# A change to a kernel

A Trainium2 kernel in raw Bass. Each change is traced through the code before it is run; then its result is given, and at the end why.

## The inputs

The reference program's inputs, by name, type and shape:

~~~text
x: float32 [8, 128, 128]
ctx_1024: float32 [8, 77, 128]
mask_1x1xSxS2_bk1: bool [1, 1, 128, 77]
L0_attn_ln_gamma: float32 [128]
L0_attn_ln_beta: float32 [128]
L0_attn_w_qkv: float32 [128, 384]
L0_attn_b_qkv: float32 [384]
L0_attn_w_out: float32 [128, 128]
L0_attn_b_out: float32 [128]
L0_xattn_Wq: float32 [128, 128]
L0_xattn_Wkv: float32 [128, 256]
L0_xattn_Wp: float32 [128, 128]
L0_xattn_bp: float32 [128]
L0_xattn_ln_g: float32 [8]
L0_xattn_ln_b: float32 [8]
L0_ffn_gate_w: float32 [8, 128]
L0_ffn_down_w: float32 [8, 64, 128]
L0_ffn_down_b: float32 [8, 64]
L0_ffn_up_w: float32 [8, 128, 64]
L0_ffn_up_b: float32 [8, 128]
L1_attn_ln_w: float32 [128]
L1_attn_ln_b: float32 [128]
L1_attn_r_w1: float32 [128, 64]
L1_attn_r_b1: float32 [64]
L1_attn_r_w2: float32 [64, 1]
L1_attn_r_b2: float32 [1]
L1_attn_Wq: float32 [128, 128]
L1_attn_bq: float32 [128]
L1_attn_Wk: float32 [128, 128]
L1_attn_bk: float32 [128]
L1_attn_Wv: float32 [128, 128]
L1_attn_bv: float32 [128]
L1_attn_Wo: float32 [128, 128]
L1_attn_bo: float32 [128]
L1_attn_in_w: float32 [128, 512]
L1_attn_conv_w: float32 [256, 4]
L1_attn_conv_b: float32 [256]
L1_attn_xproj_w: float32 [256, 40]
L1_attn_dt_w: float32 [8, 256]
L1_attn_dt_b: float32 [256]
L1_attn_A_log: float32 [256, 16]
L1_attn_Dp: float32 [256]
L1_attn_out_w: float32 [256, 128]
L1_xattn_W_q: float32 [128, 128]
L1_xattn_W_k: float32 [128, 128]
L1_xattn_W_v: float32 [128, 128]
L1_xattn_W_o: float32 [128, 128]
L1_ffn_gate_w: float32 [128, 8]
L1_ffn_Wg: float32 [8, 128, 256]
L1_ffn_Wu: float32 [8, 128, 256]
L1_ffn_Wd: float32 [8, 256, 128]
~~~

## The kernel

This version passes the check below. Parts that the changes do not touch are left out, as marked.

~~~python
from contextlib import ExitStack
import math
import numpy as np
import concourse.bass as bass
from concourse import mybir
F32 = mybir.dt.float32
BF16 = mybir.dt.bfloat16
U8 = mybir.dt.uint8
ALU = mybir.AluOpType
ACT = mybir.ActivationFunctionType
AX = mybir.AxisListType
B, T, D = 8, 128, 128
H, HD = 16, 8
G = 4
J = H // G
# ... lines 16 to 18 left out
HB = B // 2
E0, BN = 8, 64
KSEL = T // 4
TS = T - KSEL
DC, DS, DTR = 4, 16, 8
DIN = 2 * D
NH = DIN // 128
# ... lines 26 to 29 left out
class Ring:
    def __init__(self, banks, full, copied, jobs):
        self.banks, self.full, self.copied, self.jobs = banks, full, copied, jobs
        self.index = {name: n for n, name in enumerate(jobs)}
        self.filled = self.emptied = 0
    def fill(self, pe, name):
        n, size = self.filled, len(self.banks)
        assert self.jobs[n] == name, (self.jobs[n], name)
        if n >= size:
            pe.wait_ge(self.copied, n - size + 1)
        self.filled += 1
        return self.banks[n % size]
    def take(self, reader, name):
        n = self.emptied
        assert self.jobs[n] == name, (self.jobs[n], name)
        reader.wait_ge(self.full, n + 1)
        self.emptied += 1
        return self.banks[n % len(self.banks)]
    def wait_copied(self, eng, *names):
        eng.wait_ge(self.copied, max(self.index[n] for n in names) + 1)
    def drain(self, pe):
        if self.filled:
            pe.wait_ge(self.copied, self.filled)
# ... lines 53 to 59 left out
class Attention:
    def __init__(self, sem, name, nk, scale, kM, V, Wo, XB, Xout, masked=False):
        self.nk, self.scale, self.kM, self.V = nk, scale, kM, V
        self.Wo, self.XB, self.Xout, self.masked = Wo, XB, Xout, masked
# ... lines 64 to 78 left out
        self.residual_ready = sem(f"{name}_residual_ready")
        self.stats_ready = sem(f"{name}_stats_ready")
        self.var_ready = sem(f"{name}_var_ready")
        self.eps_ready = sem(f"{name}_eps_ready")
        self.rstd_ready = sem(f"{name}_rstd_ready")
# ... lines 84 to 94 stand in the diff
            + ["cumU", "va", "BC.0", "BC.1", "dposA.0", "dposA.1", "dposS.0", "dposS.1", "dl.0", "dl.1", "logits6"])
def build(nc, a, out):
    ctx = ExitStack()
    with ctx:
        _build(nc, ctx, a, out)
def _build(nc, ctx, a, out):
    def sb(name, shape, dt=F32):
        return ctx.enter_context(nc.sbuf_tensor(name, shape, dt))
    def sem(name):
        return ctx.enter_context(nc.semaphore(name))
    PS = ctx.enter_context(nc.psum_tensor("PS", [128, 8, 512], F32))
    ident = sb("ident", [128, 128])
    identb = sb("identb", [128, 128], BF16)
    before = sb("before", [128, 128])
    after = sb("after", [128, 128])
    colnum = sb("colnum", [128, 128])
    slot_base = sb("slot_base", [128, 1])
    groupmask = sb("groupmask", [128, G])
    headmask = sb("headmask", [128, J])
# ... lines 114 to 123 left out
    gbrow2 = sb("gbrow2", [128, 2, HD])
    dmask = sb("dmask", [128, HD])
    gbpick = sb("gbpick", [128, 2, HD])
# ... lines 127 to 133 left out
    gate3 = sb("gate3", [E0, D]); gate3T = sb("gate3T", [128, E0])
    down3 = untransposed[:, 4 * D:8 * D].rearrange("p (i n) -> p i n", i=4)
    down3T = sb("down3T", [128, 4 * 128]); downb3 = sb("downb3", [128, 4])
    up3 = untransposed[:, 8 * D:12 * D].rearrange("p (e c) -> p e c", e=E0)
    up3T = sb("up3T", [128, 4, D]); upb3 = sb("upb3", [E0, D])
    lnwb4 = sb("lnwb4", [128, 2])
    rw1 = sb("rw1", [128, D // 2]); rb1 = sb("rb1", [D // 2, 1]); rw2 = sb("rw2", [D // 2, 1]); rb2 = sb("rb2", [128, 1])
    Wqkvo4 = sb("Wqkvo4", [128, 4, D]); bqk4 = sb("bqk4", [128, 2]); bv4 = sb("bv4", [128, D])
# ... lines 142 to 147 stand in the diff
    gate6 = sb("gate6", [128, E1])
    X = [sb(f"X{i}", [128, B, D]) for i in range(2)]
    XH = sb("XH", [128, B, D])
    XB = sb("XB", [128, B, D])
    xT = sb("xT", [128, B, T])
    ctxT = sb("ctxT", [128, B, NC])
    qT = sb("qT", [128, B, T])
    qG = sb("qG", [128, 2, G, T])
    big = sb("big", [128, J * B * T + B * H * VW])
    kM1 = big[:, 0:J * B * T].rearrange("p (j b t) -> p j b t", j=J, b=B)
    V1 = big[:, J * B * T:].rearrange("p (b h w) -> p b h w", b=B, h=H)
    kM2 = sb("kM2", [128, J, B, NC]); V2full = sb("V2", [128, B * H * VW]); V2 = V2full[0:NC].rearrange("p (b h w) -> p b h w", b=B, h=H)
    kM5 = sb("kM5", [128, J, B, NC]); V5 = sb("V5", [NC, B, H, VW])
    mb1 = sb("mb1", [128, J]); sc2 = sb("sc2", [128, J]); sh2 = sb("sh2", [128, J]); mb4 = sb("mb4", [128, J])
    qc = sb("qc", [128, B, D]); sq = sb("sq", [128, B, D])
    hss = sb("hss", [128, B * H]); hvar = sb("hvar", [128, B * H]); hr0 = sb("hr0", [128, B * H]); hr1 = sb("hr1", [128, B * H])
    wmean = sb("wmean", [128, 2, H])
    Eb = sb("Eb", [128, 3, J, 128]); PT = sb("PT", [128, 3, J, 128]); mx = sb("mx", [128, 3, J])
    outT = sb("outT", [128, G, 128]); rs = sb("rs", [128, 2, H]); oN = sb("oN", [128, 2, D]); oNT = sb("oNT", [128, 2, D])
    R = sb("R", [128, B, D]); st = sb("st", [128, B, 6]); mv = sb("mv", [128, B, 2]); ve = sb("ve", [128, B]); rstd = sb("rstd", [128, B])
    ld = {k: sem(f"loaded_{k}") for k in ("x0", "x1", "a1", "ctx", "l2", "l5", "l3", "l4", "ssm", "g6", "bc4")}
# ... lines 169 to 171 left out
    aring = Ring([0, 1, 2, 3], sem("act_bank_full"), sem("act_bank_copied"), ACT_JOBS)
    dring = Ring([4, 5, 6, 7], sem("dve_bank_full"), sem("dve_bank_copied"), DVE_JOBS)
# ... lines 174 to 176 left out
    def event(name):
        if name not in ev:
            ev[name] = sem(name)
        return ev[name]
    at1 = Attention(sem, "at1", T, 1 / math.sqrt(HD), kM1, V1, Wo1[:], XB, X[1])
    at2 = Attention(sem, "at2", NC, math.sqrt(HD), kM2, V2, Wp2[:], XB, X[0])
    at5 = Attention(sem, "at5", NC, 1 / math.sqrt(HD), kM5, V5, W5T[:, 3, :], X[0], X[1], masked=True)
# ... lines 184 to 226 left out
    def loaded(eng, *keys):
        for k in keys:
            eng.wait_ge(ld[k], need[k])
# ... lines 230 to 233 left out
    W768 = B * TS
    du = untransposed[:].rearrange("p (h n) -> p h n", h=NH)
    xc = V2full[:, 0:NH * W768].rearrange("p (h n) -> p h n", h=NH)
    zs = V2full[:, NH * W768:2 * NH * W768].rearrange("p (h n) -> p h n", h=NH)
    delta = big[:, 0:2 * W768].rearrange("p (h n) -> p h n", h=NH)
    def spare(t):
        return t[:].rearrange("p b d -> p (b d)")[:, 0:W768]
    dA = [big[:, (2 + i) * W768:(3 + i) * W768] for i in range(2)] + [spare(X[0])]
    dBu = [big[:, (4 + i) * W768:(5 + i) * W768] for i in range(2)] + [spare(xT)]
    hst = [big[:, (6 + i) * W768:(7 + i) * W768] for i in range(2)] + [spare(sq)]
    hC = [big[:, (8 + i) * W768:(9 + i) * W768] for i in range(2)] + [spare(XB), spare(ctxN)]
    NDA, NDB, NHS, NHC = len(dA), len(dBu), len(hst), len(hC)
    kM2flat = kM2[:].rearrange("p j b n -> p (j b n)")
    Bsb = [kM2flat[:, i * W768:(i + 1) * W768] for i in range(2)]
    Csb = [kM2flat[:, 2 * W768:3 * W768], spare(XH)]
    sp_abs = big[:, 2 * W768:4 * W768].rearrange("p (h n) -> p h n", h=NH)
    sp_exp = big[:, 4 * W768:6 * W768].rearrange("p (h n) -> p h n", h=NH)
    sp_log = big[:, 6 * W768:8 * W768].rearrange("p (h n) -> p h n", h=NH)
    sp_relu = big[:, 8 * W768:10 * W768].rearrange("p (h n) -> p h n", h=NH)
    PADT = DC - 1 + T
    xpT = sb("xpT", [128, B, PADT])
    hrT = big[0:D // 2, 2 * B * T:3 * B * T].rearrange("p (b t) -> p b t", b=B)
    Srow = big[:, 0:B * T].rearrange("p (b t) -> p b t", b=B)
    scol = sb("scol", [128, B]); gt = big[:, B * T:2 * B * T].rearrange("p (b t) -> p b t", b=B); eq = V2full[:, 2 * NH * W768:2 * NH * W768 + B * T].rearrange("p (b t) -> p b t", b=B)
    rank = sb("rank", [128, B]); sel = sb("sel", [128, B]); unsel = sb("unsel", [128, B]); cumU = sb("cumU", [128, B])
    pos = sb("pos", [128, B]); posa = sb("posa", [128, B])
    Perm = gt; PermT = eq
    qTa = ctxT[:].rearrange("p b t -> p (b t)")[:, 0:B * KSEL].rearrange("p (b k) -> p b k", b=B); kMa = PT[:].rearrange("p a j t -> p (a j t)")[:, 0:J * B * KSEL].rearrange("p (j b k) -> p j b k", j=J, b=B); va = R[:, 0:2, :]
    Pa = convw[:].rearrange("p n c -> p (n c)").rearrange("p (n k) -> p n k", k=KSEL)
# ... lines 263 to 269 stand in the diff
    BCh, BCm = sqb[:, 0:W768], sqb[:, W768:2 * W768]
    dpos = qc
    hid = big[:, 0:4 * B * T].rearrange("p (t n) -> p t n", t=4)
    pooledT = sb("pooledT", [128, B])
    g8 = sb("g8", [8, 8]); m8 = sb("m8", [8, 1]); c8 = sb("c8", [8, 8]); t64 = sb("t64", [8, 8, 8]); e64 = sb("e64", [8, 8, 8])
    r8 = sb("r8", [8, 8]); cT = sb("cT", [8, 8]); cexp = sb("cexp", [128, 4, B])
    aff = sb("aff", [128, B, E1]); am = sb("am", [128, B])
    hidE = [big[:, i * NI * B * T:(i + 1) * NI * B * T].rearrange("p (i n) -> p i n", i=NI) for i in range(2)]
    Wg6 = V2full[:, 0:E1 * IW].rearrange("p (e n) -> p e n", e=E1)
    Wu6 = V2full[:, E1 * IW:2 * E1 * IW].rearrange("p (e n) -> p e n", e=E1)
    Wd6 = big[:, 2 * NI * B * T:2 * NI * B * T + E1 * NI * D].rearrange("p (e n) -> p e n", e=E1 * NI)
# ... lines 281 to 283 left out
    def _(sp):
        load(sp, "x0", "x1", "a1", "l3", "l4", "ssm", "bc4", "g6")
        sp.wait_ge(dring.full, dring.index["dl.1"] + 1)
# ... lines 287 to 295 left out
    def _(pool):
        P_ = nc.gpsimd
        def step(ins):
            pool.wait_ge(pool_step.sem, pool_step.then(ins))
# ... lines 300 to 305 left out
        affine(ident[:], ALU.not_equal, [[-1, 128]]).then_inc(const_ready, 1)
# ... lines 307 to 320 left out
        P_.tensor_tensor(out=spread8[:].rearrange("p (e c) -> p e c", e=E0), in0=spread8[:].rearrange("p (e c) -> p e c", e=E0),
                         in1=ident[0:E0, 0:E0].rearrange("p (e o) -> p e o", o=1).to_broadcast([E0, E0, BN]), op=ALU.mult)
# ... lines 323 to 337 left out
        def attention_pool(at, query_jobs, meanwhile=()):
            def queries(b):
                aring.wait_copied(pool, query_jobs[b // HB])
                if b >= 2:
                    pool.wait_ge(at.scores_ready, G * (b - 1))
# ... lines 343 to 357 left out
        def wide(bias):
            return bias[:].rearrange("p (o n) -> p o n", o=1).to_broadcast([128, B, D])
# ... lines 360 to 362 left out
        P_.tensor_tensor(out=sq[0:NC], in0=qc[0:NC], in1=qc[0:NC], op=ALU.mult).then_inc(event("k_sq"), 1)
        def residual1():
            loaded(pool, "x0", "x1", "a1")
            step(P_.tensor_tensor(out=XB[:], in0=X[0][:], in1=X[0][:], op=ALU.add))
            P_.tensor_tensor(out=XB[:], in0=XB[:], in1=wide(bo1), op=ALU.add).then_inc(at1.xb_ready, 1)
        def residual2():
            loaded(pool, "l2")
            P_.tensor_tensor(out=XB[:], in0=X[1][:], in1=wide(bp2), op=ALU.add).then_inc(at2.xb_ready, 1)
        pool.wait_ge(event("groupmask"), 1)
        attention_pool(at1, ("q1.0", "q1.1"), (residual1, lambda: value_ones(V2, V5[:])))
        dring.wait_copied(pool, "q2.0")
        pool.wait_ge(aring.full, aring.index["k2.1"] + 1)
        P_.tensor_tensor(out=sq[:, 0:HB], in0=qc[:, 0:HB], in1=qc[:, 0:HB], op=ALU.mult).then_inc(event("q_sq"), 1)
        pool.wait_ge(at1.x_ready, B)
        attention_pool(at2, ("q2T.0", "q2T.1"), (residual2,))
        loaded(pool, "ssm")
        for j in range(DC):
            P_.tensor_tensor(out=convin[:, j, :], in0=inw4[:, 0:DIN], in1=convw[:, :, j], op=ALU.mult)
        for k in range(3):
            P_.tensor_copy(xprojBC[:, :, 2 * DS * k:2 * DS * (k + 1)], xproj[:, :, DTR:])
        for h in range(NH):
            ins = P_.tensor_scalar(out=diagD[:, h, :], in0=ident[:], scalar1=Dp[:, h:h + 1], scalar2=None,
                                   op0=ALU.mult)
# ... lines 386 to 391 stand in the diff
            pool.wait_ge(event("h_ready"), n + 1)
            if n >= NHC:
                pool.wait_ge(event("hC_used"), n - NHC + 1)
            P_.tensor_tensor(out=hC[n % NHC], in0=hst[n % NHS], in1=Csb[s % 2], op=ALU.mult)\
                .then_inc(event("hC_ready"), 1)
# ... lines 397 to 400 left out
    def _(act):
        A_ = nc.scalar.activation
        def step(ins):
            act.wait_ge(act_step.sem, act_step.then(ins))
        def copy_out(name, dst, view, func=ACT.Identity, **kw):
            A_(dst, view(aring.take(act, name)), func, **kw).then_inc(aring.copied, 1)
        def masked(name, dst, view, scale, shift):
            i = aring.take(act, name)
            for j in range(J):
                ins = A_(dst(j), view(i), ACT.Identity, scale=scale[:, j:j + 1],
                         **({"bias": shift[:, j:j + 1]} if shift is not None else {}))
            ins.then_inc(aring.copied, 1)
# ... lines 413 to 418 left out
        def attention_scalar(at):
            nk = at.nk
            for s in range(NU + 15):
                if s < NU:
                    act.wait_ge(at.shifted, s + 1)
                    A_(Eb[:, s % 3, :, 0:nk], Eb[:, s % 3, :, 0:nk], ACT.Exp, scale=at.scale).then_inc(at.exp_ready, 1)
                if 1 <= s <= NU:
# ... lines 426 to 429 left out
                    A_(PT[0:nk, u % 3, :, :], bank4(3 + u % 2, nk), ACT.Copy).then_inc(at.probsT_copied, 1)
                if s >= 5 and (s - 5) % G == 0 and (s - 5) // G < B:
                    b = (s - 5) // G
                    act.wait_ge(at.pv_done, G * b + G)
                    if b:
                        act.wait_ge(at.out_ready, b)
                    A_(outT[:], bank4(5 + b % 2), ACT.Copy).then_inc(at.outT_copied, 1)
                if s >= 11 and (s - 11) % G == 0 and (s - 11) // G < B:
# ... lines 438 to 441 left out
                    A_(oNT[:, b % 2, :], PS[:, 7, 0:128], ACT.Copy).then_inc(at.normedT_copied, 1)
        def head_rstd(rows, ready, name):
            act.wait_ge(event(ready), 1)
            step(A_(hr0[0:rows], hss[0:rows], ACT.Ln, scale=1.0 / HD, bias=eps_col[0:rows]))
            A_(hr0[0:rows], hr0[0:rows], ACT.Exp, scale=-0.5).then_inc(event(name), 1)
        load(act, "ctx", "l2", "l5")
        for c in range(2):
            copy_out(f"ctxT.{c}", half(ctxT, c), bank_ctx)
        copy_out("W5T", W5T[:], bank4)
        loaded(act, "a1")
        act.wait_ge(event("small1"), 1)
        for c in range(2):
            masked(f"k5.{c}", lambda j: kM5[:, j, c * HB:(c + 1) * HB, :], bank_ctx, headmask, None)
        for c in range(2):
            copy_out(f"x0T.{c}", half(xT, c), bank4, scale=gamma1[:], bias=beta1[:])
        for c in range(2):
            copy_out(f"q1.{c}", half(qT, c), bank4, bias=bqk1[:, 0:1])
            masked(f"k1.{c}", lambda j: kM1[:, j, c * HB:(c + 1) * HB, :], bank4, headmask, mb1)
        head_rstd(NC, "k_ss", "k_rstd")
        attention_scalar(at1)
        for c in range(2):
            copy_out(f"x1T.{c}", half(xT, c), bank4)
        act.wait_ge(event("small2"), 1)
        for c in range(2):
            masked(f"k2.{c}", lambda j: kM2[:, j, c * HB:(c + 1) * HB, :], bank_ctx, sc2, sh2)
# ... lines 467 to 472 stand in the diff
        attention_scalar(at2)
        for c in range(2):
            copy_out(f"x2T.{c}", half(xT, c), bank4)
        dring.wait_copied(act, "logits8")
        A_(g8[:], g8[:], ACT.Exp).then_inc(event("gate3_exp"), 1)
        for c in range(2):
            for t in range(4):
                copy_out(f"hid.{t}.{c}", hid[:, t, c * 512:(c + 1) * 512], bank_full, ACT.Gelu, bias=downb3[:, t:t + 1])
        for c in range(2):
            copy_out(f"xnT.{c}", half(xT, c), bank4, scale=lnwb4[:, 0:1], bias=lnwb4[:, 1:2])
        for c in range(2):
            copy_out(f"router.{c}", half(hrT, c), lambda i: bank4(i, D // 2), ACT.Gelu_apprx_tanh, bias=rb1[:])
        for c in range(2):
            copy_out(f"srow.{c}", half(Srow, c), bank4, bias=rb2[:])
        for c in range(2):
# ... lines 488 to 493 stand in the diff
                for c in range(2):
# ... lines 495 to 528 stand in the diff
                act.wait_ge(event("dBu_ready"), NH * (s - 1))
            A_(Bsb[s % 2].rearrange("p (c n) -> p c n", c=2), PS[:, 4:6, 0:W384], ACT.Copy)\
                .then_inc(event("b_copied"), 1)
            if s >= 2:
                act.wait_ge(event("hC_ready"), NH * (s - 1))
            A_(Csb[s % 2].rearrange("p (c n) -> p c n", c=2), PS[:, 6:8, 0:W384], ACT.Copy)\
# ... lines 535 to 540 stand in the diff
            copy_out(f"q5.{c}", half(qT, c), bank4)
        attention_scalar(at5)
        for c in range(2):
            copy_out(f"x5T.{c}", half(xT, c), bank4)
        dring.wait_copied(act, "logits6")
        A_(aff[:], aff[:], ACT.Exp).then_inc(event("aff_exp"), 1)
        for k in range(E1 * NI * 2):
# ... lines 548 to 550 left out
            A_(silu6[k % 4], PS[:, k % 2, :], ACT.Silu).then_inc(event("silu_ready"), 1)
    @block.vector
    def _(dve):
        V_ = nc.vector
        def step(ins):
            dve.wait_ge(dve_step.sem, dve_step.then(ins))
        def take(name):
            return dring.take(dve, name)
# ... lines 559 to 584 left out
        def head_sums(rows, squares, sums):
            dve.wait_ge(event(squares), 1)
            V_.tensor_reduce(hss[0:rows], sq[0:rows].rearrange("p b (h d) -> p (b h) d", d=HD), axis=AX.X,
                             op=ALU.add).then_inc(event(sums), 1)
# ... lines 589 to 600 left out
        def attention_vector(at):
# ... lines 602 to 604 left out
            for s in range(-1, NU + 20):
                if s + 1 < NU:
# ... lines 607 to 610 left out
                    V_.tensor_reduce(mx[:, u % 3, :], scores(u), axis=AX.X, op=ALU.max).then_inc(at.max_ready, 1)
                if 0 <= s < NU:
# ... lines 613 to 615 left out
                    V_.tensor_tensor(Eb[:, s % 3, :, 0:nk], scores(s),
                                     mx[:, s % 3, :].rearrange("p (j o) -> p j o", o=1).to_broadcast([128, J, nk]),
                                     ALU.subtract).then_inc(at.shifted, 1)
# ... lines 619 to 651 left out
                if (b := row_of(17)) is not None:
                    dve.wait_ge(at.var_ready, b + 1)
                    V_.tensor_scalar(ve[:, b:b + 1], mv[:, b, 1:2], EPS, None, ALU.add).then_inc(at.eps_ready, 1)
                if (b := row_of(19)) is not None:
                    dve.wait_ge(at.rstd_ready, b + 1)
                    V_.tensor_scalar(at.Xout[:, b, :], R[:, b, :], mv[:, b, 0:1], rstd[:, b:b + 1],
                                     ALU.subtract, ALU.mult).then_inc(at.x_ready, 1)
        def wide(v, shape):
            return v.rearrange("p (b o) -> p b o", o=1).to_broadcast(shape)
        dve.wait_ge(const_ready, 1)
        step(V_.tensor_reduce(headmask[:], ident[:].rearrange("p (g j d) -> p j g d", g=G, j=J), axis=AX.XY, op=ALU.add))
        V_.tensor_reduce(groupmask[:], ident[:].rearrange("p (g c) -> p g c", g=G), axis=AX.X, op=ALU.add)\
            .then_inc(event("groupmask"), 1)
# ... lines 665 to 667 left out
        V_.tensor_scalar(mb1[:], headmask[:], bqk1[:, 1:2], None, ALU.mult).then_inc(event("small1"), 1)
# ... lines 669 to 673 left out
        for p in range(4):
            kv = PS[0:NC, take(f"kv.{p}"), :].rearrange("p (b n) -> p b n", b=2)
            V_.tensor_copy(qc[0:NC, 2 * p:2 * p + 2, :], kv[:, :, 0:D])
            V_.tensor_copy(V2[:, 2 * p:2 * p + 2, :, 0:HD], kv[:, :, D:2 * D].rearrange("p b (h d) -> p b h d", h=H))\
                .then_inc(dring.copied, 1)
        for c in range(2):
            V_.tensor_copy(V5[:, c * HB:(c + 1) * HB, :, 0:HD],
                           bank4(take(f"v5.{c}"), NC).rearrange("p b (h d) -> p b h d", h=H)).then_inc(dring.copied, 1)
# ... lines 682 to 686 left out
        V_.tensor_scalar(sh2[:], headmask[:], gb2[:, 1:2], None, ALU.mult).then_inc(event("small2"), 1)
        for c in range(2):
            i = take(f"v1.{c}")
            V_.tensor_tensor(V1[:, c * HB:(c + 1) * HB, :, 0:HD],
                             bank4(i).rearrange("p b (h d) -> p b h d", h=H),
                             bv1[:].rearrange("p (o h d) -> p o h d", o=1, h=H).to_broadcast([128, HB, H, HD]),
                             ALU.add).then_inc(dring.copied, 1)
# ... lines 694 to 701 left out
        for c in range(2):
            V_.tensor_copy(half(qc, c), bank4(take(f"q2.{c}"))).then_inc(dring.copied, 1)
        dring.wait_copied(dve, "q2.1")
        dve.wait_ge(aring.full, aring.index["k2.1"] + 1)
# ... lines 706 to 711 left out
        V_.tensor_scalar(pooledT[:], pooledT[:], 1.0 / T, None, ALU.mult).then_inc(event("pooled"), 1)
        i = take("logits8")
        step(V_.tensor_reduce(m8[:], PS[0:8, i, 0:8], axis=AX.X, op=ALU.max))
        V_.tensor_scalar(g8[:], PS[0:8, i, 0:8], m8[:], None, ALU.subtract).then_inc(dring.copied, 1)
# ... lines 716 to 732 left out
        V_.tensor_copy(cT[:], PS[0:8, take("cT"), 0:8]).then_inc(dring.copied, 1)
        V_.tensor_copy(cexp[:], PS[:, take("cexp"), 0:4 * B].rearrange("p (t b) -> p t b", t=4)).then_inc(dring.copied, 1)
        dve.wait_ge(dring.copied, dring.emptied)
# ... lines 736 to 741 left out
        for c in range(2):
            V_.tensor_tensor(half(R, c), half(X[0], c), bank4(take(f"up.{c}")), ALU.add).then_inc(dring.copied, 1)
        dve.wait_ge(dring.copied, dring.emptied)
# ... lines 745 to 748 left out
        step(V_.tensor_tensor(gt, Srow, ident[:].rearrange("p (o t) -> p o t", o=1).to_broadcast([128, B, T]), ALU.mult))
        step(V_.tensor_reduce(scol[:], gt, axis=AX.X, op=ALU.add))
        V_.tensor_tensor(gt, Srow, wide(scol[:], [128, B, T]), ALU.is_gt)
        step(V_.tensor_tensor(eq, Srow, wide(scol[:], [128, B, T]), ALU.is_equal))
        step(V_.tensor_tensor(eq, eq, before[:].rearrange("p (o t) -> p o t", o=1).to_broadcast([128, B, T]), ALU.mult))
        step(V_.tensor_tensor(gt, gt, eq, ALU.add))
        step(V_.tensor_reduce(rank[:], gt, axis=AX.X, op=ALU.add))
        step(V_.tensor_scalar(sel[:], rank[:], float(KSEL), None, ALU.is_lt))
        V_.tensor_scalar(unsel[:], sel[:], -1.0, 1.0, ALU.mult, ALU.add).then_inc(event("unsel"), 1)
        V_.tensor_copy(cumU[:], PS[:, take("cumU"), 0:B]).then_inc(dring.copied, 1)
        dve.wait_ge(dring.copied, dring.emptied)
        step(V_.tensor_scalar(posa[:], cumU[:], -1.0, slot_base[:], ALU.mult, ALU.add))
        step(V_.tensor_tensor(posa[:], posa[:], sel[:], ALU.mult))
        step(V_.tensor_tensor(pos[:], cumU[:], unsel[:], ALU.mult))
        step(V_.tensor_tensor(pos[:], pos[:], posa[:], ALU.add))
        V_.tensor_tensor(Perm, colnum[:].rearrange("p (o t) -> p o t", o=1).to_broadcast([128, B, T]),
                         wide(pos[:], [128, B, T]), ALU.is_equal).then_inc(event("perm"), 1)
        loaded(dve, "l4", "ssm")
        V_.tensor_scalar(mb4[:], headmask[:], bqk4[:, 1:2], None, ALU.mult).then_inc(event("small4"), 1)
# ... lines 768 to 773 stand in the diff
        dve.wait_ge(dring.copied, dring.emptied)
        step(V_.tensor_copy(BCh, BC))
        V_.tensor_copy(BC3[0:32], BCh[0:32])
        step(V_.tensor_tensor(BC, BC, BCh, ALU.subtract))
# ... lines 778 to 817 stand in the diff
            if m >= NHS:
                dve.wait_ge(event("hC_ready"), m - NHS + 1)
            V_.tensor_tensor_scan(hst[m % NHS], dA[m % NDA], dBu[m % NDB], 0.0, ALU.mult, ALU.add)\
                .then_inc(event("h_ready"), 1)
        for n in range(NH * DS):
# ... lines 823 to 826 left out
            V_.tensor_tensor(dBu[n % NDB], du[:, h, :], Bsb[s % 2], ALU.mult).then_inc(event("dBu_ready"), 1)
            if n >= 1:
                scan(n - 1)
        scan(NH * DS - 1)
        dve.wait_ge(event("hC_used"), NH * DS)
        for h in range(NH):
# ... lines 833 to 838 stand in the diff
        for c in range(2):
            i = take(f"dl.{c}")
            V_.scalar_tensor_tensor(half(R, c), half(X[1], c), 2.0, bank4(i), ALU.mult, ALU.add).then_inc(dring.copied, 1)
        dve.wait_ge(dring.copied, dring.emptied)
        norm_halves(R, X[0], "x4")
        dve.wait_ge(event("x4"), 2)
        attention_vector(at5)
        i = take("logits6")
        lg = PS[:, i, 0:B * E1].rearrange("p (b e) -> p b e", b=B)
        step(V_.tensor_reduce(am[:], lg, axis=AX.X, op=ALU.max))
        V_.tensor_tensor(aff[:], lg, wide(am[:], [128, B, E1]), ALU.subtract).then_inc(dring.copied, 1)
        dve.wait_ge(dring.copied, dring.emptied)
        dve.wait_ge(event("aff_exp"), 1)
        step(V_.tensor_reduce(am[:], aff[:], axis=AX.X, op=ALU.add))
        step(V_.reciprocal(am[:], am[:]))
        step(V_.tensor_tensor(aff[:], aff[:], wide(am[:], [128, B, E1]), ALU.mult))
        dve.wait_ge(at5.x_ready, B)
        for e in range(E1 + 1):
# ... lines 857 to 866 left out
            if e >= 1:
                p = e - 1
                for c in range(2):
                    dve.wait_ge(event("down_ready"), 2 * p + c + 1)
                    for b4 in range(HB):
# ... lines 872 to 874 left out
                        V_.scalar_tensor_tensor(R[:, b, :], PS[:, 4 + (2 * p + c) % 4, b4 * D:(b4 + 1) * D],
                                                aff[:, b, p:p + 1], (R if p else X[1])[:, b, :],
                                                ALU.mult, ALU.add).then_inc(event("summed"), 1)
# ... lines 878 to 880 left out
    def _(pe):
        M_ = nc.tensor.matmul
        def fill(ring, name):
            return ring.fill(pe, name)
# ... lines 885 to 888 left out
        def transposes(name, srcs, rows, cols):
            i = fill(aring, name)
            for k, src in enumerate(srcs):
                ins = nc.tensor.transpose(PS[0:cols, i, k * rows:(k + 1) * rows], src, ident[0:rows, 0:rows])
            ins.then_inc(aring.full, 1)
        def product(ring, name, lhsT, rhs, rows=128, cols=512):
            i = fill(ring, name)
            M_(PS[0:rows, i, 0:cols], lhsT, rhs, start=True, stop=True).then_inc(ring.full, 1)
        def row_products(ring, name, lhsTs, rhs, rows=128, width=D):
# ... lines 898 to 900 left out
            ins.then_inc(ring.full, 1)
# ... lines 902 to 905 left out
        def attention_tensor(at):
            nk = at.nk
            aring.drain(pe)
            dring.drain(pe)
            for s in range(-2, NU + 15):
# ... lines 911 to 931 left out
                if (b := row_of(10)) is not None:
# ... lines 933 to 935 left out
                    nc.tensor.transpose(PS[:, 7, 0:128], oN[:, b % 2, :], ident[:]).then_inc(at.normedT_ready, 1)
                if (b := row_of(12)) is not None:
                    pe.wait_ge(at.normedT_copied, b + 1)
                    M_(PS[:, 7, 128:256], oNT[:, b % 2, :], at.Wo, start=True, stop=True).then_inc(at.proj_ready, 1)
# ... lines 940 to 976 left out
        for c in range(2):
            aring.wait_copied(pe, f"x0T.{c}")
            product(aring, f"q1.{c}", Wqkv1[:, 0:D], half(xT, c))
            product(aring, f"k1.{c}", Wqkv1[:, D:2 * D], half(xT, c))
# ... lines 981 to 983 left out
        x_transposed("x1T", X[1], at1.x_ready, HB)
        pe.wait_ge(event("kn_ready"), 1)
        for c in range(2):
            transposes(f"k2.{c}", [sq[0:NC, b, :] for b in range(c * HB, (c + 1) * HB)], NC, 128)
        pe.wait_ge(event("w2_centred"), 2)
        for c in range(2):
            aring.wait_copied(pe, f"x1T.{c}")
            row_products(dring, f"q2.{c}", [xT[:, b, :] for b in range(c * HB, (c + 1) * HB)], Wq2[:])
        loaded(pe, "l3")
# ... lines 993 to 998 stand in the diff
            transposes(f"q2T.{c}", [sq[:, b, :] for b in range(c * HB, (c + 1) * HB)], 128, 128)
        attention_tensor(at2)
        x_transposed("x2T", X[0], at2.x_ready, HB)
        pe.wait_ge(event("pooled"), 1)
        product(dring, "logits8", pooledT[:], gate3T[:], 8, 8)
        for c in range(2):
            for t in range(4):
                product(aring, f"hid.{t}.{c}", down3T[:, t * 128:(t + 1) * 128], half(xT, c))
        pe.wait_ge(event("c8_ready"), 1)
        i = fill(dring, "cT")
        nc.tensor.transpose(PS[0:8, i, 0:8], c8[:], ident[0:8, 0:8]).then_inc(dring.full, 1)
        dring.wait_copied(pe, "cT")
        i = fill(dring, "cexp")
        for t in range(4):
            ins = M_(PS[:, i, t * B:(t + 1) * B], spread8[:, t * 128:(t + 1) * 128], cT[:], start=True, stop=True)
        ins.then_inc(dring.full, 1)
        for c in range(2):
            pe.wait_ge(event("hid_scaled"), 4 * (c + 1))
            i = fill(dring, f"up.{c}")
# ... lines 1018 to 1023 left out
            ins.then_inc(dring.full, 1)
        loaded(pe, "l4")
        x_transposed("xnT", XH, event("xh4"), 1)
        for c in range(2):
            aring.wait_copied(pe, f"xnT.{c}")
            product(aring, f"router.{c}", rw1[:], half(xT, c), rows=D // 2)
        for c in range(2):
            aring.wait_copied(pe, f"router.{c}")
            product(aring, f"srow.{c}", rw2[:].to_broadcast([D // 2, 128]), half(hrT, c))
        pe.wait_ge(event("unsel"), 1)
        product(dring, "cumU", after[:], unsel[:], cols=B)
# ... lines 1035 to 1037 left out
        for c in range(2):
            i = fill(aring, f"xpT.{c}")
            for b4 in range(HB):
                ins = M_(PS[:, i, b4 * T:(b4 + 1) * T], XH[:, c * HB + b4, :], Perm[:, c * HB + b4, :], start=True, stop=True)
            ins.then_inc(aring.full, 1)
        loaded(pe, "ssm")
# ... lines 1044 to 1060 stand in the diff
        i = fill(dring, "va")
        for b in range(B):
# ... lines 1063 to 1116 stand in the diff
                pe.wait_ge(event("b_copied"), s)
                pe.wait_ge(event("c_copied"), s)
            for k in range(2):
                for c in range(2):
                    ins = M_(PS[:, 4 + 2 * k + c, 0:W384], part_pick[:, DS * k + s:DS * k + s + 1].to_broadcast([96, 128]),
                             BC3[:, c * W384:(c + 1) * W384], start=True, stop=True)
            ins.then_inc(event("bc_ready"), 1)
        def accumulate(s):
            for h in range(NH):
                n = NH * s + h
                pe.wait_ge(event("hC_ready"), n + 1)
                for c in range(2):
                    ins = M_(PS[:, 2 * h + c, 0:W384], ident[:], hC[n % NHC][:, c * W384:(c + 1) * W384], start=False,
                             stop=(s == DS - 1))
                ins.then_inc(event("hC_used"), 1)
        for s in range(DS):
            spread(s)
            if s >= 2:
                accumulate(s - 2)
# ... lines 1136 to 1141 stand in the diff
                b = c * HB + b4
                for h in range(NH):
                    ins = M_(PS[0:TS, i, b4 * D:(b4 + 1) * D], xc[:, h, b * TS:(b + 1) * TS], outw4[:, h, :],
                             start=(h == 0), stop=(h == NH - 1))
            ins.then_inc(dring.full, 1)
        for c in range(2):
            dring.wait_copied(pe, f"dposS.{c}")
            i = fill(dring, f"dl.{c}")
            for b4 in range(HB):
                b = c * HB + b4
                ins = M_(PS[:, i, b4 * D:(b4 + 1) * D], PermT[:, b, :], dpos[:, b, :], start=True, stop=True)
            ins.then_inc(dring.full, 1)
        x_transposed("x4T", X[0], event("x4"), 1)
        for c in range(2):
            aring.wait_copied(pe, f"x4T.{c}")
            product(aring, f"q5.{c}", W5T[:, 0, :], half(xT, c))
        attention_tensor(at5)
        loaded(pe, "g6")
# ... lines 1160 to 1162 left out
        dring.drain(pe)
# ... lines 1164 to 1215 left out
~~~

## The check

Each version is built for the chip and then run in the instruction-level simulator with its race detector on. The run must end, and the outputs must be finite and agree with the reference within bounds. A version can fail by a data race, a semaphore race, a deadlock, NaN or inf, wrong values, a read of memory that it has not written, or a refusal by the build. The simulator fills memory that was never written with NaN and refuses most reads of bytes that still belong to an earlier tile. The race detector takes semaphore waits and drains, with what follows from them, as order. Queue order serves between TensorE's matmuls and transposes, except in the row-tile case below; on another engine it does not order a compute instruction's write after an earlier compute instruction's read, whatever the distance. It also counts as data races, when nothing orders them, two engines on one PSUM bank and 32-partition quadrant, reads included; two matmuls from different row tiles of one tiling mode into one bank and quadrant; and two Pool instructions in which different Q7 cores both read or both write the same 16 partitions, the cores being counted from each operand's start partition. A wait on an engine's compute instruction covers its earlier compute instructions. Most reads of SBUF or PSUM bytes last written under another tensor's name are refused, padding included.

## Change 1, to the kernel above

~~~diff
--- before.py
+++ after.py
@@ -84,11 +84,11 @@
         self.x_ready = sem(f"{name}_x_ready")
         self.xb_ready = sem(f"{name}_xb_ready")
 ACT_JOBS = (["ctxT.0", "ctxT.1", "W5T", "k5.0", "k5.1", "x0T.0", "x0T.1", "q1.0", "k1.0", "q1.1", "k1.1"]
-            + ["x1T.0", "x1T.1", "k2.0", "k2.1", "down3T", "up3T", "gate3T", "q2T.0", "q2T.1"]
+            + ["x1T.0", "x1T.1", "k2.0", "k2.1", "down3T", "up3T", "gate3T", "xprojT", "Wdt.0", "Wdt.1", "q2T.0", "q2T.1"]
             + ["x2T.0", "x2T.1"] + [f"hid.{t}.{c}" for c in range(2) for t in range(4)]
             + ["xnT.0", "xnT.1", "router.0", "router.1", "srow.0", "srow.1", "permT.0", "permT.1", "xpT.0", "xpT.1"]
-            + [f"conv.{h}.{c}" for h in range(2) for c in range(2)] + [f"z.{h}.{c}" for h in range(2) for c in range(2)]
-            + ["qa", "ka", "dt.0", "dt.1"] + [f"delta.{h}.{c}" for h in range(2) for c in range(2)]
+            + ["qa", "ka"] + [f"conv.{h}.{c}" for h in range(2) for c in range(2)]
+            + [f"z.{h}.{c}" for h in range(2) for c in range(2)] + [f"delta.{h}.{c}" for h in range(2) for c in range(2)]
             + ["oaT"] + ["x4T.0", "x4T.1", "q5.0", "q5.1", "x5T.0", "x5T.1"])
 DVE_JOBS = (["kv.0", "kv.1", "kv.2", "kv.3", "v5.0", "v5.1", "v1.0", "v1.1", "q2.0", "q2.1"]
             + ["logits8", "cT", "cexp", "up.0", "up.1"]
@@ -142,6 +142,8 @@
     posbias = sb("posbias", [128, D])
     inw4 = sb("inw4", [128, 2 * DIN]); convw = sb("convw", [128, DIN, DC]); convb = sb("convb", [128, NH])
     convin = sb("convin", [128, DC, DIN])
+    xprojT = sb("xprojT", [DTR, NH, 128])
+    Wdt = sb("Wdt", [128, NH, DIN])
     xproj = sb("xproj", [128, NH, DTR + 2 * DS]); dtw = sb("dtw", [DTR, DIN]); dtb = sb("dtb", [128, NH])
     Alog = sb("Alog", [128, NH, DS]); Aneg = sb("Aneg", [128, NH, DS]); Dp = sb("Dp", [128, NH])
     outw4 = sb("outw4", [128, NH, D]); diagD = sb("diagD", [128, NH, 128])
@@ -263,7 +265,7 @@
     PaT = XB[:].rearrange("p b d -> p (b d)").rearrange("p (n k) -> p n k", k=KSEL)
     mxa = sb("mxa", [128, 2 * H]); sma = sb("sma", [128, 2 * H])
     oa, oaT = R[:, 2:4, :], R[:, 4:6, :]
-    dtp = qT[0:DTR].rearrange("p b t -> p (b t)")[:, 0:W768]
+    qGa = qG[:].rearrange("p i g t -> p (i g t)").rearrange("p (g b k) -> p g b k", g=G, b=B)
     Ebflat = Eb[0:96].rearrange("p a j t -> p (a j t)")
     sqb = sq[0:96].rearrange("p b d -> p (b d)").bitcast(BF16)
     BC, BC3 = Ebflat[:, 0:W768], Ebflat[:, W768:].bitcast(BF16)[:, 0:W768]
@@ -386,6 +388,10 @@
         ins.then_inc(event("ssm_weights"), 1)
         rstds()
         rstds()
+        aring.wait_copied(pool, "qa")
+        P_.tensor_tensor(out=qGa, in0=qTa.rearrange("p (o b) k -> p o b k", o=1).to_broadcast([128, G, B, KSEL]),
+                         in1=groupmask[:].rearrange("p (g o q) -> p g o q", o=1, q=1).to_broadcast([128, G, B, KSEL]),
+                         op=ALU.mult).then_inc(event("qa_copies"), 1)
         for n in range(NH * DS):
             s = n // NH
             pool.wait_ge(event("c_copied"), s + 1)
@@ -467,6 +473,9 @@
         copy_out("down3T", down3T[:], bank_full)
         copy_out("up3T", up3T[:], bank4)
         copy_out("gate3T", gate3T[:], lambda i: PS[:, i, 0:E0])
+        copy_out("xprojT", xprojT[:], lambda i: PS[0:DTR, i, 0:NH * 128].rearrange("p (h n) -> p h n", h=NH))
+        for h in range(NH):
+            copy_out(f"Wdt.{h}", Wdt[:, h, :], lambda i: PS[:, i, 0:DIN])
         head_rstd(128, "q_ss", "q_rstd")
         for c in range(2):
             copy_out(f"q2T.{c}", half(qT, c), bank4, scale=gb2[:, 0:1], bias=gb2[:, 1:2])
@@ -488,6 +497,10 @@
             copy_out(f"permT.{c}", half(PermT, c), bank4)
         for c in range(2):
             copy_out(f"xpT.{c}", xpT[:, c * HB:(c + 1) * HB, DC - 1:], bank4, scale=lnwb4[:, 0:1], bias=lnwb4[:, 1:2])
+        copy_out("qa", qTa, lambda i: PS[:, i, 0:B * KSEL].rearrange("p (b k) -> p b k", b=B), bias=bqk4[:, 0:1])
+        act.wait_ge(event("small4"), 1)
+        masked("ka", lambda j: kMa[:, j, :, :], lambda i: PS[:, i, 0:B * KSEL].rearrange("p (b k) -> p b k", b=B),
+               headmask, mb4)
         W384 = HB * TS
         for dst, name in ((xc, "conv"), (zs, "z")):
             for h in range(NH):
@@ -495,34 +508,29 @@
                     kw = {"bias": convb[:, h:h + 1]} if name == "conv" else {}
                     copy_out(f"{name}.{h}.{c}", dst[:, h, c * W384:(c + 1) * W384], lambda i: PS[:, i, 0:W384],
                              ACT.Silu, **kw)
-        copy_out("qa", qTa, lambda i: PS[:, i, 0:B * KSEL].rearrange("p (b k) -> p b k", b=B), bias=bqk4[:, 0:1])
-        act.wait_ge(event("small4"), 1)
-        masked("ka", lambda j: kMa[:, j, :, :], lambda i: PS[:, i, 0:B * KSEL].rearrange("p (b k) -> p b k", b=B),
-                    headmask, mb4)
-        for c in range(2):
-            copy_out(f"dt.{c}", dtp[:, c * W384:(c + 1) * W384], lambda i: PS[0:DTR, i, 0:W384])
+        act.wait_ge(event("pa_shifted"), 1)
+        A_(Pa, Pa, ACT.Exp, scale=1 / math.sqrt(HD)).then_inc(event("pa_exp"), 1)
+        A_(Aneg[:], Alog[:], ACT.Exp).then_inc(event("a_exp"), 1)
         for h in range(NH):
             for c in range(2):
                 i = aring.take(act, f"delta.{h}.{c}")
                 w = slice(c * W384, (c + 1) * W384)
                 A_(sp_abs[:, h, w], PS[:, i, 0:W384], ACT.Abs, bias=dtb[:, h:h + 1])
                 A_(sp_relu[:, h, w], PS[:, i, 0:W384], ACT.Relu, bias=dtb[:, h:h + 1]).then_inc(aring.copied, 1)
-        act.wait_ge(aring.copied, aring.emptied)
-        step(A_(sp_exp, sp_abs, ACT.Exp, scale=-1.0))
-        A_(sp_log, sp_exp, ACT.Ln, bias=1.0).then_inc(event("softplus_parts"), 1)
-        loaded(act, "ssm")
-        A_(Aneg[:], Alog[:], ACT.Exp).then_inc(event("a_exp"), 1)
-        act.wait_ge(event("pa_shifted"), 1)
-        A_(Pa, Pa, ACT.Exp, scale=1 / math.sqrt(HD)).then_inc(event("pa_exp"), 1)
-        copy_out("oaT", oaT, lambda i: PS[:, i, 0:256].rearrange("p (b t) -> p b t", b=2))
+            act.wait_ge(aring.copied, aring.emptied)
+            A_(sp_exp[:, h, :], sp_abs[:, h, :], ACT.Exp, scale=-1.0).then_inc(event("sp_exp"), 1)
+        for h in range(NH):
+            act.wait_ge(event("sp_exp"), h + 1)
+            A_(sp_log[:, h, :], sp_exp[:, h, :], ACT.Ln, bias=1.0).then_inc(event("sp_log"), 1)
         def decay(n):
             s, h = n // NH, n % NH
+            if n < NH:
+                act.wait_ge(event("delta_ready"), n + 1)
             if n >= NDA:
                 act.wait_ge(event("h_ready"), n - NDA + 1)
             A_(dA[n % NDA].rearrange("p (b t) -> p b t", b=B)[:, :, 1:TS],
                delta[:, h, :].rearrange("p (b t) -> p b t", b=B)[:, :, 1:TS],
                ACT.Exp, scale=Aneg[:, h, s:s + 1]).then_inc(event("dA_ready"), 1)
-        act.wait_ge(event("delta_ready"), 1)
         for s in range(DS):
             act.wait_ge(event("bc_ready"), s + 1)
             if s >= 2:
@@ -535,6 +543,7 @@
                 .then_inc(event("c_copied"), 1)
             for h in range(NH):
                 decay(NH * s + h)
+        copy_out("oaT", oaT, lambda i: PS[:, i, 0:256].rearrange("p (b t) -> p b t", b=2))
         for c in range(2):
             copy_out(f"x4T.{c}", half(xT, c), bank4)
         for c in range(2):
@@ -768,6 +777,13 @@
         V_.tensor_tensor(va, PS[:, take("va"), 0:256].rearrange("p (b n) -> p b n", b=2),
                          bv4[:].rearrange("p (o n) -> p o n", o=1).to_broadcast([128, 2, D]), ALU.add)\
             .then_inc(dring.copied, 1)
+        dve.wait_ge(event("sa_ready"), 1)
+        Sa = PS[:, 4:8, 0:256].rearrange("p g (n k) -> p g n k", k=KSEL)
+        step(V_.tensor_reduce(mxa[:].rearrange("p (g n) -> p g n", g=G), Sa, axis=AX.X, op=ALU.max))
+        for g in range(G):
+            ins = V_.tensor_tensor(Pa[:, 8 * g:8 * g + 8, :], Sa[:, g], wide(mxa[:, 8 * g:8 * g + 8], [128, 8, KSEL]),
+                                   ALU.subtract)
+        ins.then_inc(event("pa_shifted"), 1)
         W384 = HB * TS
         for c in range(2):
             V_.tensor_copy(BC[:, c * W384:(c + 1) * W384], PS[0:96, take(f"BC.{c}"), 0:W384]).then_inc(dring.copied, 1)
@@ -778,40 +794,32 @@
         step(V_.tensor_copy(BCm, BC))
         V_.tensor_copy(BC3[32:64], BCm[32:64])
         V_.tensor_tensor(BC3[64:96], BC[64:96], BCm[64:96], ALU.subtract).then_inc(event("bc_parts"), 1)
-        dve.wait_ge(event("sa_ready"), 1)
-        Sa = PS[:, 0:4, 0:256].rearrange("p g (n k) -> p g n k", k=KSEL)
-        step(V_.tensor_reduce(mxa[:].rearrange("p (g n) -> p g n", g=G), Sa, axis=AX.X, op=ALU.max))
-        for g in range(G):
-            ins = V_.tensor_tensor(Pa[:, 8 * g:8 * g + 8, :], Sa[:, g], wide(mxa[:, 8 * g:8 * g + 8], [128, 8, KSEL]),
-                                   ALU.subtract)
-        ins.then_inc(event("pa_shifted"), 1)
-        dve.wait_ge(event("softplus_parts"), 1)
-        step(V_.tensor_scalar(sp_abs, sp_exp, 1.0, -1.0, ALU.add, ALU.add))
-        step(V_.tensor_tensor(sp_abs, sp_exp, sp_abs, ALU.subtract))
-        step(V_.tensor_tensor(sp_abs, sp_abs, sp_log, ALU.add))
-        step(V_.tensor_tensor(delta, sp_abs, sp_relu, ALU.add))
-        dve.wait_ge(event("a_exp"), 1)
-        V_.tensor_scalar(Aneg[:], Aneg[:], -1.0, None, ALU.mult)
-        for i in range(NDA):
-            V_.memset(dA[i].rearrange("p (b t) -> p b t", b=B)[:, :, 0:1], 0.0)
-        V_.tensor_tensor(du, delta, xc, ALU.mult).then_inc(event("delta_ready"), 1)
-        dve.wait_ge(event("delta_ready"), 1)
         dve.wait_ge(event("pa_exp"), 1)
         step(V_.tensor_reduce(sma[:], Pa, axis=AX.X, op=ALU.add))
         step(V_.reciprocal(sma[:], sma[:]))
         step(V_.tensor_tensor(Pa, Pa, wide(sma[:], [128, 2 * H, KSEL]), ALU.mult))
         V_.transpose(PaT.rearrange("p n k -> p (n k)"), Pa.rearrange("p n k -> p (n k)")).then_inc(event("paT"), 1)
+        dve.wait_ge(event("a_exp"), 1)
+        V_.tensor_scalar(Aneg[:], Aneg[:], -1.0, None, ALU.mult)
+        for h in range(NH):
+            dve.wait_ge(event("sp_exp"), h + 1)
+            step(V_.tensor_scalar(sp_abs[:, h, :], sp_exp[:, h, :], 1.0, -1.0, ALU.add, ALU.add))
+            step(V_.tensor_tensor(sp_abs[:, h, :], sp_exp[:, h, :], sp_abs[:, h, :], ALU.subtract))
+            step(V_.tensor_tensor(sp_relu[:, h, :], sp_abs[:, h, :], sp_relu[:, h, :], ALU.add))
+        for i in range(NDA):
+            V_.memset(dA[i].rearrange("p (b t) -> p b t", b=B)[:, :, 0:1], 0.0)
+        for h in range(NH):
+            dve.wait_ge(event("sp_log"), h + 1)
+            V_.tensor_tensor(delta[:, h, :], sp_log[:, h, :], sp_relu[:, h, :], ALU.add).then_inc(event("delta_ready"), 1)
+        for h in range(NH):
+            dve.wait_ge(event("delta_ready"), h + 1)
+            ins = V_.tensor_tensor(du[:, h, :], delta[:, h, :], xc[:, h, :], ALU.mult)
+        step(ins)
         dve.wait_ge(event("oa_ready"), 1)
         for c in range(4):
             ins = V_.tensor_copy(oa[32 * c:32 * c + 32, :, :],
                                  PS[32 * c:32 * c + 32, 4 + c, 0:256].rearrange("p (b n) -> p b n", b=2))
         ins.then_inc(event("oa_copied"), 1)
-        loaded(dve, "bc4")
-        for c in range(2):
-            V_.tensor_tensor(dpos[TS:T, c * HB:(c + 1) * HB, :],
-                             PS[TS:T, take(f"dposA.{c}"), :].rearrange("p (b n) -> p b n", b=HB),
-                             posbias[TS:T, :].rearrange("p (o n) -> p o n", o=1).to_broadcast([KSEL, HB, D]),
-                             ALU.add).then_inc(dring.copied, 1)
         def scan(m):
             dve.wait_ge(event("dBu_ready"), m + 1)
             dve.wait_ge(event("dA_ready"), m + 1)
@@ -833,6 +841,12 @@
             ins = V_.tensor_tensor(xc[:, h, :].rearrange("p (c n) -> p c n", c=2), PS[:, 2 * h:2 * h + 2, 0:W384],
                                    zs[:, h, :].rearrange("p (c n) -> p c n", c=2), ALU.mult)
         ins.then_inc(event("y_gated"), 1)
+        loaded(dve, "bc4")
+        for c in range(2):
+            V_.tensor_tensor(dpos[TS:T, c * HB:(c + 1) * HB, :],
+                             PS[TS:T, take(f"dposA.{c}"), :].rearrange("p (b n) -> p b n", b=HB),
+                             posbias[TS:T, :].rearrange("p (o n) -> p o n", o=1).to_broadcast([KSEL, HB, D]),
+                             ALU.add).then_inc(dring.copied, 1)
         for c in range(2):
             V_.tensor_copy(dpos[0:TS, c * HB:(c + 1) * HB, :],
                            PS[0:TS, take(f"dposS.{c}"), :].rearrange("p (b n) -> p b n", b=HB)).then_inc(dring.copied, 1)
@@ -993,6 +1007,14 @@
         transposes("down3T", [down3[:, k, :] for k in range(4)], 128, 128)
         transposes("up3T", [up3[:, 2 * k:2 * k + 2, :].rearrange("p e c -> p (e c)") for k in range(4)], 128, 128)
         transposes("gate3T", [gate3[:]], E0, 128)
+        loaded(pe, "ssm")
+        i = fill(aring, "xprojT")
+        for h in range(NH):
+            ins = nc.tensor.transpose(PS[0:DTR, i, h * 128:(h + 1) * 128], xproj[:, h, 0:DTR], ident[:])
+        ins.then_inc(aring.full, 1)
+        aring.wait_copied(pe, "xprojT")
+        for h in range(NH):
+            product(aring, f"Wdt.{h}", xprojT[:, h, :], dtw[:], cols=DIN)
         pe.wait_ge(event("v_ones"), 2)
         pe.wait_ge(event("qn_ready"), 1)
         for c in range(2):
@@ -1044,17 +1066,6 @@
         pe.wait_ge(event("ssm_weights"), 1)
         aring.wait_copied(pe, "xpT.1")
         W384 = HB * TS
-        for h in range(NH):
-            for c in range(2):
-                i = fill(aring, f"conv.{h}.{c}")
-                for j in range(DC):
-                    ins = M_(PS[:, i, 0:W384], convin[:, j, 128 * h:128 * h + 128],
-                             xpT[:, c * HB:(c + 1) * HB, j:j + TS], start=(j == 0), stop=(j == DC - 1))
-                ins.then_inc(aring.full, 1)
-        for h in range(NH):
-            for c in range(2):
-                product(aring, f"z.{h}.{c}", inw4[:, DIN + 128 * h:DIN + 128 * h + 128],
-                        xpT[:, c * HB:(c + 1) * HB, DC - 1:DC - 1 + TS], cols=W384)
         chosen = xpT[:, :, DC - 1 + TS:]
         product(aring, "qa", Wqkvo4[:, 0, :], chosen, cols=B * KSEL)
         product(aring, "ka", Wqkvo4[:, 1, :], chosen, cols=B * KSEL)
@@ -1063,54 +1074,58 @@
             n, c = b // 4, b % 4
             ins = M_(PS[32 * c:32 * c + 32, i, n * D:(n + 1) * D], chosen[:, b, :], Wqkvo4[:, 2, :], start=True, stop=True)
         ins.then_inc(dring.full, 1)
+        def conv(h):
+            for c in range(2):
+                i = fill(aring, f"conv.{h}.{c}")
+                for j in range(DC):
+                    ins = M_(PS[:, i, 0:W384], convin[:, j, 128 * h:128 * h + 128],
+                             xpT[:, c * HB:(c + 1) * HB, j:j + TS], start=(j == 0), stop=(j == DC - 1))
+                ins.then_inc(aring.full, 1)
+        conv(0)
+        dring.drain(pe)
+        aring.wait_copied(pe, "ka")
+        pe.wait_ge(event("qa_copies"), 1)
+        for g in range(G):
+            for b in range(B):
+                n, c = b // 4, b % 4
+                ins = M_(PS[32 * c:32 * c + 32, 4 + g, n * 128:(n + 1) * 128].rearrange("p (j k) -> p j k", j=J),
+                         qGa[:, g, b, :], kMa[:, :, b, :], start=True, stop=True)
+        ins.then_inc(event("sa_ready"), 1)
+        conv(1)
+        for h in range(NH):
+            for c in range(2):
+                product(aring, f"z.{h}.{c}", inw4[:, DIN + 128 * h:DIN + 128 * h + 128],
+                        xpT[:, c * HB:(c + 1) * HB, DC - 1:DC - 1 + TS], cols=W384)
         aring.wait_copied(pe, "conv.1.1")
-        for c in range(2):
-            w = slice(c * W384, (c + 1) * W384)
-            i = fill(aring, f"dt.{c}")
-            for h in range(NH):
-                ins = M_(PS[0:DTR, i, 0:W384], xproj[:, h, 0:DTR], xc[:, h, w], start=(h == 0), stop=(h == NH - 1))
-            ins.then_inc(aring.full, 1)
+        pe.wait_ge(event("pa_shifted"), 1)
         for c in range(2):
             w = slice(c * W384, (c + 1) * W384)
             i = fill(dring, f"BC.{c}")
             for h in range(NH):
                 ins = M_(PS[0:96, i, 0:W384], xprojBC[:, h, :], xc[:, h, w], start=(h == 0), stop=(h == NH - 1))
             ins.then_inc(dring.full, 1)
-        aring.wait_copied(pe, "dt.1")
         for h in range(NH):
             for c in range(2):
-                product(aring, f"delta.{h}.{c}", dtw[:, 128 * h:128 * h + 128], dtp[:, c * W384:(c + 1) * W384], cols=W384)
-        aring.drain(pe)
-        for g in range(G):
-            for b in range(B):
-                n, c = b // 4, b % 4
-                ins = M_(PS[32 * c:32 * c + 32, g, n * 128:(n + 1) * 128].rearrange("p (j k) -> p j k", j=J),
-                         qTa[32 * g:32 * g + 32, b, :], kMa[32 * g:32 * g + 32, :, b, :], start=True, stop=True)
-        ins.then_inc(event("sa_ready"), 1)
+                i = fill(aring, f"delta.{h}.{c}")
+                for k in range(NH):
+                    ins = M_(PS[:, i, 0:W384], Wdt[:, k, 128 * h:128 * h + 128], xc[:, k, c * W384:(c + 1) * W384],
+                             start=(k == 0), stop=(k == NH - 1))
+                ins.then_inc(aring.full, 1)
         pe.wait_ge(event("paT"), 1)
         dring.drain(pe)
-        for c in range(4):
-            r = slice(32 * c, 32 * c + 32)
-            for n in range(2):
-                for hh in range(H):
-                    g, j = hh // J, hh % J
+        for n in range(2):
+            for hh in range(H):
+                g, j = hh // J, hh % J
+                for c in range(4):
+                    r = slice(32 * c, 32 * c + 32)
                     ins = M_(PS[r, 4 + c, n * D + hh * HD:n * D + (hh + 1) * HD], PaT[r, 8 * g + 4 * n + j, :],
                              va[r, n, hh * HD:(hh + 1) * HD], start=True, stop=True)
         ins.then_inc(event("oa_ready"), 1)
-        pe.wait_ge(event("oa_copied"), 1)
-        transposes("oaT", [oa[:, n, :] for n in range(2)], 128, 128)
-        aring.wait_copied(pe, "oaT")
-        for c in range(2):
-            i = fill(dring, f"dposA.{c}")
-            for b4 in range(HB):
-                ins = M_(PS[TS:T, i, b4 * D:(b4 + 1) * D], oaT[:, c, 32 * b4:32 * b4 + 32], Wqkvo4[:, 3, :],
-                         start=True, stop=True)
-            ins.then_inc(dring.full, 1)
         aring.drain(pe)
         for h in range(NH):
             for c in range(2):
                 M_(PS[:, 2 * h + c, 0:W384], diagD[:, h, :], xc[:, h, c * W384:(c + 1) * W384], start=True, stop=False)
-        dring.drain(pe)
+        pe.wait_ge(event("oa_copied"), 1)
         pe.wait_ge(event("bc_parts"), 1)
         def spread(s):
             if s:
@@ -1136,6 +1151,14 @@
         accumulate(DS - 2)
         accumulate(DS - 1)
         pe.wait_ge(event("y_gated"), 1)
+        transposes("oaT", [oa[:, n, :] for n in range(2)], 128, 128)
+        aring.wait_copied(pe, "oaT")
+        for c in range(2):
+            i = fill(dring, f"dposA.{c}")
+            for b4 in range(HB):
+                ins = M_(PS[TS:T, i, b4 * D:(b4 + 1) * D], oaT[:, c, 32 * b4:32 * b4 + 32], Wqkvo4[:, 3, :],
+                         start=True, stop=True)
+            ins.then_inc(dring.full, 1)
         for c in range(2):
             i = fill(dring, f"dposS.{c}")
             for b4 in range(HB):
~~~

### Trace

**Step 1, the hunks in order.**
- ACT_JOBS: `xprojT, Wdt.0, Wdt.1` enter before `q2T.0`. `qa, ka` move ahead of conv and z, and `dt.*` goes.
- New tensors `xprojT` [8,2,128] and `Wdt` [128,2,256]. `dtp` (in qT) goes, and `qGa` views qG.
- Pool: a product into qGa, with event `qa_copies`.
- ScalarE: copies for the new jobs; qa and ka earlier; exp of Pa and Alog before delta; softplus per half with `sp_exp` and `sp_log`; `decay` waits per half; `loaded(act,"ssm")` goes; the oaT copy moves after the scan.
- VectorE: Sa in banks 4-7 before BC; softplus per half; dposA after `y_gated`.
- TensorE: xprojT/Wdt early; conv split; scores with K=128; delta from Wdt; oa loops exchanged; one `dring.drain(pe)` gone; oaT and dposA after `y_gated`.

**Step 2, ring order.** `fill` and `take` assert names. TensorE fills gate3T, xprojT, Wdt.0, Wdt.1, q2T; ScalarE takes the same order. Later TensorE fills qa, ka, conv.0.0, conv.0.1, conv.1.0, conv.1.1, z ×4, delta ×4, oaT, x4T. The new list agrees, and so do ScalarE's takes. On the other ring, numbering from kv.0=0: va=16, BC=17,18, dposA=19,20, dposS=21,22, dl=23,24. Fill and take both follow that. Indices in `wait_copied` come from the list, so the shift by three carries through.

**Step 3, the folded weight.** The transpose puts `xproj[:, h, 0:DTR]` into PS[0:8, i, h*128:...], copied to xprojT[:, h, :]. `aring.wait_copied(pe, "xprojT")` precedes its read. Wdt.h = xprojT[:,h,:].T @ dtw is [128,256], one bank. Delta half h sums over k of Wdt[:,k,128h:128h+128].T @ xc[:,k], which equals dtw.T applied to the old dt. First trip h=0,c=0: k=0 start, k=1 stop, 384 columns. The last, h=1,c=1, uses columns 128:256. Operands are fp32 and within 128 partitions. The new `loaded(pe, "ssm")` depends on `load(sp, ... "ssm", ...)`; SP's visible wait comes only afterwards. The body of `load` is left out.

**Step 4, are ssm bytes ordered for ScalarE without its own wait?** `A_(Aneg[:], Alog[:], ACT.Exp)` and bias dtb follow takes of `xprojT`, whose TensorE increment comes after `loaded(pe,"ssm")`. The detector follows such chains, so Alog is ordered.

**Step 5, qGa.** qG has 2·4·128=1024 elements and qGa needs 4·8·32=1024. All operands are partition plus three dims in SBUF, legal for Pool. `aring.wait_copied(pool, "qa")` orders the ctxT data, and through TensorE's fill order also the last at2 reads of qG. Pool waited for `groupmask` earlier. Masking rows outside group g makes a K=128 product equal the old 32-row product. At g=0,b=0 the output is partitions 0:32 of bank 4; at g=3,b=7 it is partitions 96:128 of bank 7, columns 128:256. Sa now reads banks 4:8 with the same index 8g+4n+j. At5's later queries wait for q5 copies, which TensorE produced after these reads.

**Step 6, banks around the scores.** `dring.drain(pe)` waits for va to be copied before banks 4-7 are written. conv(1) and z use banks 0-3. BC would overwrite bank 5 (17%4=1), but `pe.wait_ge(event("pa_shifted"), 1)` comes first, and its increment sits on the last subtraction. Cycle test: VectorE waits for `sa_ready`, TensorE for qa_copies and ka, ka for small4, and small4 is issued on VectorE before va. ScalarE finishes z before waiting for pa_shifted, so TensorE's rings keep moving. No cycle forms.

**Step 7, oa with c innermost.** Row tiles differ between neighbours: could they share a bank and quadrant? Row tile 32c always writes bank 4+c, so for c=0..3 the banks are 4,5,6,7. `dring.drain(pe)` and `paT` precede. Each product is a single start=True, so cleared bits harm no partial sum: the Trainium skill's PSUM page says clearing touches bits, not data.

**Step 8, softplus halves.** With W=768, sp_abs is big[2W:4W], sp_exp [4W:6W], sp_log [6W:8W], sp_relu [8W:10W].
- For h=0 ScalarE writes abs and relu, waits for `aring.copied`, then exp increments sp_exp to 1. VectorE waits for 1 before overwriting sp_abs[0]. h=1 repeats this with 2.
- Does VectorE disturb sp_exp while Ln reads it? It only reads sp_exp; dBu[0], the same bytes as sp_exp[0], is written after both `sp_log` waits.
- The memsets hit dA[0], dA[1], the bytes of sp_abs, after the stepped reads.
- delta = log + (correction + relu): the sum is regrouped, with fp32 rounding only.
- hst[0] overlays sp_log[0], whose read is closed by `dve.wait_ge(event("delta_ready"), h + 1)`. Pool's hC[0] on sp_relu[0] waits for h_ready, which follows.
- `step(ins)` on the last du covers the h=0 product too.

**Step 9, scan start.** The Bsb copy no longer follows a ScalarE wait on delta_ready. It still waits for `bc_ready`; TensorE's first spread waits for `oa_copied` and `bc_parts`, both after older users of kM2 and XH. Decay 0 waits for delta_ready 1 and decay 1 for 2; decay 2 inherits them, and its reuse rule begins at n=3. The memset columns precede delta_ready on VectorE, so the scan's read of them is ordered through dA_ready. Aneg's negation precedes it as well. PaT lies in XB, the bytes of hC[2]; Pool's write at n=2 waits for c_copied 2, hence for spreads issued after the oa products.

**Step 10, the removed drain.** Before spread(0), banks 4-7 last held oa, read by VectorE; `pe.wait_ge(event("oa_copied"), 1)` closes that. BC was drained before oa. Banks 0-3 are freed by `aring.drain(pe)` before the diagD products.

**Step 11, the tail.** oaT is filled after `y_gated`, so the Y banks have been read. dposA takes banks 7 and 4. Their last reader was ScalarE at s=15: y_gated follows hC_used 32, hence hC_ready 32, hence c_copied 16, and b_copied is earlier on that engine. oa in R[:,2:4] and oaT in R[:,4:6] are untouched during the scan. VectorE takes dposA before dposS, in TensorE's order. dl waits for dposS copies, which cover dposA; R is overwritten only after dl is full, past the reads of oa and oaT. The oaT copy on ScalarE waits only for TensorE, which by then needs nothing more from ScalarE's loop.

**Step 12, space and semaphores.** Growth is 1024+2048=3072 bytes per partition and two net semaphores. Neither total can be formed, since declarations are left out.

**Step 13, weighing.** No fault was found. The riskiest new access is the score write into banks 4-7 and its reuse by BC, closed by `dring.drain(pe)` and `pe.wait_ge(event("pa_shifted"), 1)`. Next is the per-half overlay in big, closed by the sp_exp, sp_log and delta_ready waits. What remains open is unseen declarations and load bodies. The forecast is a pass.

Verdict before the run: it passes the check (chance of passing: 88 in 100).

### Result

The version passed the check.

## Why change 1 passed

A near version failed with a data race:

~~~text
RaceCondition: Single-core race (core 0)
WRITE(big) without proper synchronization with prior op READ(big) which is Activation instruction #258, but this WRITE is only synchronized with Activation instructions through #253.
Prior Instruction I-1006 : ACT Activation wait:S[act_bank_copied]>=55 out=[dt.float32@big_set+3072:[[8192, 128], [1, 768]]] in=[dt.float32@big_set+1536:[[8192, 128], [1, 768]], 0, -1, 0] func=ActivationFunctionType.Exp  update:S[sp_exp]++1
Current Instruction I-2407 : DVE Memset out=[dt.float32@big_set+1536:[[8192, 128], [96, 8]]] mode=Const constant=0 
~~~

From that version to this one:

~~~diff
--- before.py
+++ after.py
@@ -802,6 +802,4 @@
         dve.wait_ge(event("a_exp"), 1)
         V_.tensor_scalar(Aneg[:], Aneg[:], -1.0, None, ALU.mult)
-        for i in range(NDA):
-            V_.memset(dA[i].rearrange("p (b t) -> p b t", b=B)[:, :, 0:1], 0.0)
         for h in range(NH):
             dve.wait_ge(event("sp_exp"), h + 1)
@@ -809,4 +807,6 @@
             step(V_.tensor_tensor(sp_abs[:, h, :], sp_exp[:, h, :], sp_abs[:, h, :], ALU.subtract))
             step(V_.tensor_tensor(sp_relu[:, h, :], sp_abs[:, h, :], sp_relu[:, h, :], ALU.add))
+        for i in range(NDA):
+            V_.memset(dA[i].rearrange("p (b t) -> p b t", b=B)[:, :, 0:1], 0.0)
         for h in range(NH):
             dve.wait_ge(event("sp_log"), h + 1)
~~~

The easiest place to break is the shared storage in `big`. With W768 = 768, `sp_abs` starts at element 1536 and `dA[0]`, `dA[1]` lie over its two halves. The `V_.memset` of the first columns of `dA` therefore overwrites input that ScalarE's `Exp` reads.

Here the memsets follow the loop with `dve.wait_ge(event("sp_exp"), h + 1)`. By its second trip VectorE has waited for both Exp instructions, and each `step` has also completed its own use of `sp_abs`.

The near version put the memsets before that loop, behind only `dve.wait_ge(event("a_exp"), 1)`. ScalarE issues the Aneg Exp first, then two Abs and two Relu for h = 0, then the Exp of `sp_abs`. That count fits the message: synchronized through #253, prior read #258. I-1006 reads 768 elements at 1536 and writes at 3072, which is `sp_exp` half 0. I-2407 is the Memset at 1536, step 96, count 8, which is `dA[0]`.

The deciding rule is the message's and the check's: a write needs a wait covering the other engine's earlier read. The architecture page agrees that engines synchronize only through semaphores. Later, `sp_log` and `delta_ready` guard the other overlays.

On a chip. No chip run of this version is shown, and a pass in the simulator leaves that open.

The trace in hindsight. The forecast was right. Step 8 decided it: "The memsets hit dA[0], dA[1], the bytes of sp_abs, after the stepped reads", together with its `sp_exp` waits of 1 and 2. That is the place where the near version raced.

Step 2 is false in "the shift by three carries through": conv moves by +5, z by +5, qa and ka by -5, delta by +1. Three holds only from q2T through xpT. Looking names up in the list keeps the waits right anyway.

The pass settles for the simulator the doubts about space and semaphore totals in step 12 and about the left-out `load` body in steps 3 and 4. Those steps rested partly on unprinted lines.

To carry over. When a joint wait is split into per-half events and buffers share bytes, check every write to the overlay, small memsets included, against the event that covers the other engine's last read of those bytes.
